# A change to a kernel

A Trainium2 kernel in Tile for eight cores. Each change is traced through the code before it is run; then its result is given, and at the end why.

## The inputs

From the reference program:

~~~python
kernel_name = 'mk_sandwich_d1_jaxref_r4_9164ea'
~~~

The reference program's inputs, by name, type and shape, before any split over the cores:

~~~text
L0_attn_x: bfloat16 [8, 512, 512]
L0_attn_w_qkv: bfloat16 [512, 1536]
L0_attn_w_o: bfloat16 [512, 512]
L0_ffn_ln1_w: bfloat16 [512]
L0_ffn_ln2_w: bfloat16 [512]
L0_ffn_kv_d_w: bfloat16 [512, 128]
L0_ffn_q_d_w: bfloat16 [512, 128]
L0_ffn_k_u_w: bfloat16 [128, 256]
L0_ffn_v_u_w: bfloat16 [128, 512]
L0_ffn_q_u_w: bfloat16 [128, 256]
L0_ffn_rope_k_w: bfloat16 [512, 256]
L0_ffn_rope_q_w: bfloat16 [128, 256]
L0_ffn_o_w: bfloat16 [512, 512]
L0_ffn_sh_gate: bfloat16 [512, 256]
L0_ffn_sh_up: bfloat16 [512, 256]
L0_ffn_sh_down: bfloat16 [256, 512]
L0_ffn_r_gate: bfloat16 [7, 512, 256]
L0_ffn_r_up: bfloat16 [7, 512, 256]
L0_ffn_r_down: bfloat16 [7, 256, 512]
L0_ffn_router_w: bfloat16 [512, 7]
L0_ffn_router_b: bfloat16 [7]
~~~

## The kernel

This version passes the check below.

~~~python
import numpy as np
import ml_dtypes
import concourse.bass as bass
from concourse import mybir
from concourse.libnrt import PhysicalAddress, get_dma_mask_from_physical, logical_to_physical_core_id
AF = mybir.ActivationFunctionType
ALU = mybir.AluOpType
BF = mybir.dt.bfloat16
F32 = mybir.dt.float32
NB = 4
NH = 16
LAT_PE, LAT = 215.0, 130.0
BIAS = {"DVE": 300.0}
SUM_LO, SUM_HI = 2.0 ** -80, 2.0 ** 80
STAGE = {
    "ln1": (0, 1, 2, 3), "qk": (0, 100, 200, 300), "v": (0, 100, 200, 300), "a1": (0, 100, 200, 300),
    "wo": (0, 100, 200, 300), "lat": (0, 100, 200, 300), "a2": (0, 100, 200, 300), "wo2": (0, 100, 200, 300),
    "rt": (0, 100, 200, 300), "moe": (1000, 1100, 1200, 1300),
}
RESERVE = {"g": 2, "gu": 1, "y": 1}
class Buf:
    def __init__(self, make, cls=None):
        self.make, self.cls, self.tile, self.slot = make, cls, None, None
        self.writers, self.readers, self.left = [], [], 0
    @property
    def t(self):
        if self.tile is None:
            self.tile = self.make()
        return self.tile
    def __getitem__(self, k):
        return self.t[k]
class Sched:
    def __init__(self, limits):
        self.ops, self.limits = [], limits
    def op(self, eng, dur, reads, writes, fn, prio=0.0):
        if not isinstance(eng, (list, tuple)):
            eng, dur, fn = [eng], [dur], [fn]
        i = len(self.ops)
        preds = set()
        for b in reads:
            preds.update(b.writers)
        for b in writes:
            preds.update(b.readers)
        for b in set(reads) | set(writes):
            b.left += 1
        for b in reads:
            b.readers.append(i)
        for b in writes:
            b.writers.append(i)
        preds.discard(i)
        self.ops.append((eng, dur, preds, list({*reads, *writes}), fn, prio))
        return i
    def run(self, window=120.0):
        ops = self.ops
        n = len(ops)
        succ = [[] for _ in range(n)]
        npred = [len(o[2]) for o in ops]
        for i, o in enumerate(ops):
            for p in o[2]:
                succ[p].append(i)
        ready_t = [0.0] * n
        avail = {i for i in range(n) if npred[i] == 0}
        free = {}
        slots = {c: [0.0] * k for c, k in self.limits.items()}
        banks, used = [0.0] * 8, {"g": 0, "s": 0, "gu": 0, "y": 0}
        order, chosen = [], {}
        while avail:
            cands = []
            res = dict(RESERVE, s=4 if any(b.cls == "s" and b.slot is None for i in avail for b in ops[i][3]) else 0)
            for i in avail:
                eng, dur, preds, bufs, fn, prio = ops[i]
                est = ready_t[i]
                ok, need = True, {}
                for b in bufs:
                    if b.cls is not None and b.slot is None:
                        need[b.cls] = need.get(b.cls, 0) + 1
                for c, k in need.items():
                    sl = slots.get(c, [])
                    if c in used:
                        if c in ("gu", "y"):
                            held = sum(max(used[d], res[d]) for d in used if d != c)
                        else:
                            held = sum(used.values()) - used[c]
                        sl = banks if used[c] + k <= self.limits[c] and held + used[c] + k <= 8 else []
                    if len(sl) < k:
                        ok = False
                        break
                    est = max(est, sorted(sl)[k - 1])
                if ok:
                    k = min(range(len(eng)), key=lambda k: (max(est, free.get(eng[k], 0.0)) + dur[k] + BIAS.get(eng[k], 0.0), k))
                    cands.append((max(est, free.get(eng[k], 0.0)), prio, i, k))
            assert cands, "scheduler deadlock"
            m = min(c[0] for c in cands)
            est, prio, i, k = min((c for c in cands if c[0] <= m + window), key=lambda c: (c[1], c[2]))
            eng, dur, preds, bufs, fn, prio = ops[i]
            eng, dur = eng[k], dur[k]
            chosen[i] = (eng, fn[k])
            avail.discard(i)
            end = est + dur
            free[eng] = end
            order.append((est, len(order), i))
            for b in bufs:
                if b.cls is not None and b.slot is None:
                    sl = banks if b.cls in used else slots[b.cls]
                    sl.remove(min(sl))
                    b.slot = True
                    if b.cls in used:
                        used[b.cls] += 1
                b.left -= 1
                if b.left == 0 and b.cls is not None:
                    (banks if b.cls in used else slots[b.cls]).append(end + LAT)
                    if b.cls in used:
                        used[b.cls] -= 1
            for j in succ[i]:
                pe = ops[j][0][0] == "PE"
                lat = 2000.0 if eng == "SP" else 0.0 if (eng == "PE" and pe) else LAT_PE if eng == "PE" or pe else LAT
                ready_t[j] = max(ready_t[j], end + lat)
                npred[j] -= 1
                if npred[j] == 0:
                    avail.add(j)
        assert len(order) == n, "unreachable operations"
        order.sort()
        self.makespan = max(free.values())
        for _, _, i in order:
            chosen[i][1]()
class Direct:
    def __init__(self):
        self.limits = {}
    def op(self, eng, dur, reads, writes, fn, prio=0.0):
        (fn[0] if isinstance(fn, list) else fn)()
def input_shard_spec():
    return {"L0_attn_x": (("core_a", "core_b", "hbm"), None, None)}
def _tables():
    bf = ml_dtypes.bfloat16
    ident = np.eye(128, dtype=np.float32)
    t = np.arange(512, dtype=np.float32)
    def tab(hd):
        inv = (1.0 / 10000.0 ** (np.arange(0, hd, 2, dtype=np.float32) / hd)).astype(np.float32)
        ang = np.outer(inv, t).astype(np.float32)
        return np.cos(ang), np.sin(ang)
    c, s = tab(32)
    cos1 = np.tile(np.concatenate([c, c], 0), (4, 1))
    sin1 = np.tile(np.concatenate([s, s], 0), (4, 1))
    c, s = tab(16)
    one, zero = np.ones((16, 512), np.float32), np.zeros((16, 512), np.float32)
    cos2 = np.tile(np.concatenate([one, c, c], 0), (4, 1))
    sin2 = np.tile(np.concatenate([zero, s, s], 0), (4, 1))
    p1 = np.zeros((128, 128), np.float32)
    p2 = np.zeros((128, 128), np.float32)
    for h in range(4):
        b = 32 * h
        for i in range(16):
            p1[b + 16 + i, b + i] = -1.0
            p1[b + i, b + 16 + i] = 1.0
        for i in range(8):
            p2[b + 24 + i, b + 16 + i] = -1.0
            p2[b + 16 + i, b + 24 + i] = 1.0
    e = np.zeros((4, 128, 128), np.float32)
    for j in range(8):
        odd, r, c0 = j // 4, 16 * j, 32 * (j % 4) + 16
        for i in range(16):
            e[odd, r + i, c0 + i] = 1.0
        for i in range(8):
            e[2 + odd, r + 8 + i, c0 + i] = -1.0
            e[2 + odd, r + i, c0 + 8 + i] = 1.0
    cosu, sinu = np.tile(np.concatenate([c, c], 0), (8, 1)), np.tile(np.concatenate([s, s], 0), (8, 1))
    small = np.concatenate([ident, p1, p2, *e], 1).astype(bf)
    big = np.concatenate([cos1, sin1, cos2, sin2, cosu, sinu], 1).astype(bf)
    return small, big
def kernel(tc, ins, outs):
    nc = tc.nc
    V, A, G, PE = nc.vector, nc.scalar, nc.gpsimd, nc.tensor
    x_in = ins["L0_attn_x"][0]
    EPS = 1e-5
    SC = float(1.0 / np.sqrt(32.0))
    small_np, big_np = _tables()
    small_d = nc.inline_tensor(small_np, name="c_small")
    big_d = nc.inline_tensor(big_np, name="c_big")
    out = outs[0]
    with (
        tc.sbuf_pool(name="w", bufs=1) as wp,
        tc.sbuf_pool(name="act", bufs=2) as ap,
        tc.sbuf_pool(name="pp", bufs=6) as ppool,
        tc.sbuf_pool(name="al", bufs=1) as al,
        tc.psum_pool(name="ps", bufs=1) as ps,
    ):
        S = Sched({"g": 3, "s": 4, "gu": 4, "y": 2})
        def keep(t):
            b = Buf(None)
            b.tile = t
            return b
        def load(dst, src, bytes_, buf, dst_tile=None):
            S.op("SP", max(385.0, bytes_ / 330.0), [], [buf], lambda: nc.sync.dma_start(out=dst, in_=src), -1000.0)
        x_t = [wp.tile([128, 512], BF, name=f"x{b}") for b in range(NB)]
        small = wp.tile([128, 896], BF, name="small")
        big = al.tile([128, 4, 512], BF, name="big", offset=16384)
        wqkv = [al.tile([128, 4, 512], BF, name=f"wqkv{i}", offset=4096 * i) for i in range(3)]
        wo1 = al.tile([128, 4, 512], BF, name="wo1", offset=20480)
        lnw = wp.tile([128, 2, 4], BF, name="lnw")
        wlat_r = al.tile([128, 4, 256], BF, name="wlat_r", offset=12288)
        wrk_r = al.tile([128, 4, 256], BF, name="wrk_r", offset=14336)
        wku_r = wp.tile([128, 3, 256], BF, name="wku_r")
        wvu = wp.tile([128, 512], BF, name="wvu")
        wo2 = al.tile([128, 4, 512], BF, name="wo2", offset=24576)
        wrt = wp.tile([128, 4, 7], BF, name="wrt")
        rbb = wp.tile([128, 7], BF, name="rbb")
        wgu = [wp.tile([128, 4, 512], BF, name=f"wgu{e}") for e in range(8)]
        wdn = [wp.tile([128, 2, 512], BF, name=f"wdn{e}") for e in range(8)]
        mhalf = wp.tile([128, 2], F32, name="mhalf")
        iota8 = wp.tile([128, 8], F32, name="iota8")
        lnwf = wp.tile([128, 2, 4], F32, name="lnwf")
        vaug = [[wp.tile([128, NH, 33], BF, name=f"vaug{a}_{b}") for b in range(NB)] for a in range(2)]
        wlat = wp.tile([128, 4, 256], BF, name="wlat")
        wrk = al.tile([128, 4, 256], BF, name="wrk", offset=28672)
        tabu = al.tile([128, 2, 512], BF, name="tabu", offset=30720)
        wku = wp.tile([128, NH, 32], BF, name="wku")
        wq2 = wp.tile([128, NH, 32], BF, name="wq2")
        ident, P1, P2 = small[:, 0:128], small[:, 128:256], small[:, 256:384]
        spread = lambda i: small[:, 384 + 128 * i:512 + 128 * i]
        X = [keep(t) for t in x_t]
        SMALL, SMALL2, TAB = keep(small), keep(small), [keep(big), keep(big), keep(tabu)]
        WQKV = [keep(t) for t in wqkv]
        WO1, WO2, WVU, WRT, RBB, LNW = keep(wo1), keep(wo2), keep(wvu), keep(wrt), keep(rbb), keep(lnw)
        WLATR, WRKR, WKUR = keep(wlat_r), keep(wrk_r), [keep(wku_r) for _ in range(3)]
        WLAT, WRK, WKU, WQ2 = keep(wlat), keep(wrk), keep(wku), keep(wq2)
        WGU, WDN = [keep(t) for t in wgu], [keep(t) for t in wdn]
        MHALF, IOTA, LNWF = keep(mhalf), keep(iota8), keep(lnwf)
        VA = [[keep(vaug[a][b]) for b in range(NB)] for a in range(2)]
        K1 = 1024
        wq_v = ins["L0_attn_w_qkv"].rearrange("(k p) c -> p k c", p=128)
        rows = lambda n: ins["L0_ffn_" + n].rearrange("(k p) c -> p k c", p=128)
        load(x_t[0][:], x_in[0:128, :], 128 * K1, X[0])
        load(small[:, 0:256], small_d[:, 0:256], 64 * K1, SMALL)
        load(wqkv[0][:], wq_v[:, :, 0:512], 512 * K1, WQKV[0])
        load(x_t[1][:], x_in[128:256, :], 128 * K1, X[1])
        load(big[:, 0:2, :], big_d[:, 0:1024].rearrange("p (a t) -> p a t", a=2), 256 * K1, TAB[0])
        load(wqkv[1][:], wq_v[:, :, 512:1024], 512 * K1, WQKV[1])
        load(x_t[2][:], x_in[256:384, :], 128 * K1, X[2])
        load(wqkv[2][:], wq_v[:, :, 1024:1536], 512 * K1, WQKV[2])
        load(x_t[3][:], x_in[384:512, :], 128 * K1, X[3])
        load(wo1[:], ins["L0_attn_w_o"].rearrange("(k p) c -> p k c", p=128), 512 * K1, WO1)
        load(lnw[:, 0, :], ins["L0_ffn_ln1_w"].rearrange("(k p) -> p k", p=128), 1, LNW)
        load(lnw[:, 1, :], ins["L0_ffn_ln2_w"].rearrange("(k p) -> p k", p=128), 1, LNW)
        load(wlat_r[:, :, 0:128], rows("kv_d_w"), 128 * K1, WLATR)
        load(wlat_r[:, :, 128:256], rows("q_d_w"), 128 * K1, WLATR)
        load(wrk_r[:], rows("rope_k_w"), 256 * K1, WRKR)
        load(small[:, 256:896], small_d[:, 256:896], 160 * K1, SMALL2)
        load(tabu[:], big_d[:, 2048:3072].rearrange("p (a t) -> p a t", a=2), 256 * K1, TAB[2])
        for i, n in enumerate(("k_u_w", "q_u_w", "rope_q_w")):
            load(wku_r[:, i, :], ins["L0_ffn_" + n][:, :], 64 * K1, WKUR[i])
        load(big[:, 2:4, :], big_d[:, 1024:2048].rearrange("p (a t) -> p a t", a=2), 256 * K1, TAB[1])
        load(wvu[:], ins["L0_ffn_v_u_w"][:, :], 128 * K1, WVU)
        load(wo2[:], rows("o_w"), 512 * K1, WO2)
        load(wrt[:], rows("router_w"), 8 * K1, WRT)
        load(rbb[:], ins["L0_ffn_router_b"][:].partition_broadcast(128), 1, RBB)
        for e in range(8):
            gs, us, ds_ = ((ins["L0_ffn_sh_" + n] if e == 0 else ins["L0_ffn_r_" + n][e - 1]) for n in ("gate", "up", "down"))
            load(wgu[e][:, :, 0:256], gs.rearrange("(k p) c -> p k c", p=128), 256 * K1, WGU[e])
            load(wgu[e][:, :, 256:512], us.rearrange("(k p) c -> p k c", p=128), 256 * K1, WGU[e])
            load(wdn[e][:], ds_.rearrange("(k p) c -> p k c", p=128), 256 * K1, WDN[e])
        both = ["DVE", "Pool"]
        def pool(dur, reads, writes, fn, prio):
            S.op("Pool", dur, reads, writes, fn, prio)
        pool(60, [], [MHALF], lambda: G.memset(mhalf[:], -0.5), -1)
        warm = wp.tile([128, 512], BF, name="warm")
        WARM = keep(warm)
        S.op("DVE", 200, [], [WARM], lambda: V.memset(warm[:], 0.0), -5)
        pwarm = Buf(lambda: ps.tile([128, 512], F32, name="pwarm", tag="bank", bufs=8), "g")
        for _ in range(8):
            S.op("PE", 427, [WARM], [pwarm], lambda: PE.matmul(pwarm[:], warm[:, 0:128], warm[:], start=True, stop=True), -5)
        for a in range(2):
            for b in range(NB):
                pool(80, [], [VA[a][b]], lambda t=vaug[a][b]: G.memset(t[:, :, 32:33], 1.0), 50 + 200 * a + 10 * b)
        pool(300, [], [WKU], lambda: G.memset(wku[:, :, 16:32], 0.0), 60)
        pool(200, [], [IOTA], lambda: G.iota(iota8[:], pattern=[[1, 8]], base=0, channel_multiplier=0,
                                             allow_small_or_imprecise_dtypes=True), 300)
        pool(100, [LNW], [LNWF], lambda: G.tensor_copy(lnwf[:], lnw[:]), 60)
        for k in range(4):
            S.op(both, [200, 894], [WLATR, LNWF], [WLAT], [lambda k=k, E=E: E.tensor_scalar(
                wlat[:, k, :], wlat_r[:, k, :], lnwf[:, 0, k:k + 1], None, op0=ALU.mult) for E in (V, G)], 70)
        for k in range(4):
            S.op(both, [200, 894], [WRKR, LNWF], [WRK], [lambda k=k, E=E: E.tensor_scalar(
                wrk[:, k, :], wrk_r[:, k, :], lnwf[:, 0, k:k + 1], None, op0=ALU.mult) for E in (V, G)], 80)
        for i, (dst, B, o0) in enumerate(((wku, WKU, 0), (wq2, WQ2, 0), (wq2, WQ2, 16))):
            S.op(both, [150, 336], [WKUR[i]], [B], [lambda i=i, dst=dst, o0=o0, E=E: E.tensor_copy(
                dst[:, :, o0:o0 + 16], wku_r[:, i, :].rearrange("p (h c) -> p h c", h=NH)) for E in (V, G)], 85)
        tri = wp.tile([128, 128], BF, name="tri")
        TRI = keep(tri)
        pool(60, [], [TRI], lambda: G.memset(tri[:], 1.0), 55)
        pool(240, [TRI], [TRI], lambda: G.affine_select(
            tri[:], tri[:], pattern=[[1, 128]], base=0, channel_multiplier=-1, compare_op=ALU.is_ge, fill=0.0), 55)
        GROUP = {"xT": ("T4", 6), "a1_oTs": ("T4", 6), "a2_oTs": ("T4", 6), "yT": ("T4", 6),
                 "xn": ("TK", 5), "hn": ("TK", 5), "o": ("TK", 5), "QT": ("QT", 5), "QT2": ("QT", 5)}
        def sb(name, shape, dt, bufs):
            pool = ppool if name.startswith("pt") else ap
            tag, bufs = GROUP.get(name, (name, bufs))
            S.limits.setdefault(tag, bufs)
            return Buf(lambda: pool.tile(list(shape), dt, name=name, tag=tag, bufs=bufs), tag)
        def pst(name, cls, shape=(128, 512), dt=F32):
            return Buf(lambda: ps.tile(list(shape), dt, name=name, tag="bank", bufs=8), cls)
        def per_block(name, shape, dt):
            return [keep(wp.tile(shape, dt, name=f"{name}{b}")) for b in range(NB)]
        KT = per_block("KT", [128, 4, 128], BF), per_block("KTb", [128, 4, 128], BF)
        U = per_block("U", [128, 512], F32)
        CSH = per_block("CSH", [128, 1], F32)
        H = per_block("H", [128, 512], F32)
        HT = per_block("HT", [128, 4, 128], BF)
        WT = per_block("WT", [128, 8], BF)
        OUT = [keep(wp.tile([128, 520 if b == 2 else 512], BF, name=f"OUT{b}")) for b in range(NB)]
        REC = wp.tile([128, 2, NB, NH], F32, name="REC")
        RB, SAFE = [], False
        def rstd_of(src, sl, scale, bias, name, prio):
            t = sb(name + "_t", [128, 1], F32, 4)
            r = sb(name + "_r", [128, 1], F32, 4)
            S.op(both, [75, 151], [src], [t], [lambda E=E: E.tensor_scalar(
                t[:], src[:, sl], scale, bias, op0=ALU.mult, op1=ALU.add) for E in (V, G)], prio)
            S.op("Pool", 510, [t, MHALF], [r], lambda: G.tensor_tensor(r[:], t[:], mhalf[:, 0:1], op=ALU.pow), prio)
            return r
        def stats(src, name, prio):
            st = sb(name + "_st", [128, 6], F32, 4)
            mv = sb(name + "_mv", [128, 2], F32, 4)
            S.op("DVE", 602, [src], [st], lambda: V.bn_stats(st[:], src[:]), prio)
            S.op("DVE", 75, [st], [mv], lambda: V.bn_aggr(mv[:], st[:]), prio)
            return mv
        def transpose4(src, name, prio, flat=lambda t: t[:]):
            pt = pst(name, "g", (128, 4, 128), BF)
            def f():
                for k in range(4):
                    PE.transpose(pt[:, k, :], flat(src)[:, 128 * k:128 * (k + 1)], ident)
            S.op("PE", 264, [src, SMALL], [pt], f, prio)
            return pt
        def copy4(src, name, prio, shape=(128, 4, 128), bufs=4):
            d = sb(name, shape, BF, bufs)
            n = int(np.prod(shape[1:]))
            S.op(["ACT", "DVE"], [50 + n * 0.834, 65 + n * 1.05], [src], [d], [lambda: A.copy(d[:], src[:]), lambda: V.tensor_copy(d[:], src[:])], prio)
            return d
        def rope(pq, a, b, dst, name, prio):
            qb = sb("qb", [128, 4, 128], BF, 4)
            S.op("ACT", 478, [pq], [qb], lambda: A.copy(qb[:], pq[:]), prio)
            pr = pst(name + "_rot", "g", (128, 4, 128))
            S.op("PE", 263, [qb, SMALL if a == 0 else SMALL2], [pr], lambda: PE.matmul(
                pr[:].rearrange("p a t -> p (a t)"), P1 if a == 0 else P2,
                qb[:].rearrange("p a t -> p (a t)"), start=True, stop=True), prio)
            cosb = big[:, 2 * a, 128 * b:128 * (b + 1)].unsqueeze(1).to_broadcast([128, 4, 128])
            sinb = big[:, 2 * a + 1, 128 * b:128 * (b + 1)].unsqueeze(1).to_broadcast([128, 4, 128])
            t1 = sb("t1", [128, 4, 128], BF, 3)
            t2 = sb("t2", [128, 4, 128], BF, 4)
            S.op(both, [335, 1107], [qb, TAB[a]], [t1], [lambda E=E: E.tensor_mul(t1[:], qb[:], cosb) for E in (V, G)], prio)
            S.op("DVE", 602, [pr], [t2], lambda: V.tensor_mul(t2[:], pr[:], sinb), prio)
            S.op("DVE", 335, [t1, t2], [dst], lambda: V.tensor_add(dst[:], t1[:], t2[:]), prio)
        def attention(a, b, q, name, prio):
            nk = b + 1
            nh = {1: 4, 2: 2, 3: 1, 4: 1}[nk]
            ptiles = {}
            if nh == 4:
                groups = [[4 * t + r for t in range(4)] for r in range(4)]
            elif nh == 2:
                groups = [[4 * t + r for t in (2 * th, 2 * th + 1)] for th in range(2) for r in range(4)]
            else:
                groups = [[h] for h in range(NH)]
            o = sb("o", [128, NH, 32], BF, 4)
            def scores(quad):
                sps = [pst("s", "s", (128, nh, nk, 128)) for _ in quad]
                def f():
                    for i in range(nh):
                        for kb in range(nk):
                            for hs, sp in zip(quad, sps):
                                t, r = hs[i] // 4, hs[i] % 4
                                PE.matmul(sp[:, i, kb, :], KT[a][kb][32 * r:32 * r + 32, t, :],
                                          q[32 * r:32 * r + 32, t, :], start=True, stop=True)
                S.op("PE", 220 + nh * nk * 66, [q] + [KT[a][kb] for kb in range(nk)], sps, f, prio)
                for g0 in (0, 2):
                    pt = sb("pt", [128, 2 * nh, nk, 128], BF, 8)
                    def mask(lo, m, pt=pt):
                        d = lambda: pt[:, lo:lo + m, b, :]
                        S.op(both, [70 + m * 66, 124 + m * 114], [pt, TRI], [pt], [
                            lambda: V.tensor_mul(d(), d(), tri[:].unsqueeze(1).to_broadcast([128, m, 128])),
                            lambda: G.affine_select(d(), d(), pattern=[[0, m], [1, 128]], base=0,
                                                    channel_multiplier=-1, compare_op=ALU.is_ge, fill=0.0)], prio)
                    for j in range(2):
                        hs, sp = quad[g0 + j], sps[g0 + j]
                        S.op("ACT", 52 + nh * nk * 107, [sp], [pt], lambda pt=pt, sp=sp, j=j: A.activation(
                            pt[:, nh * j:nh * (j + 1), :, :], sp[:], AF.Exp, scale=SC), prio)
                        for i, h in enumerate(hs):
                            ptiles[h] = (pt, nh * j + i)
                        if nh > 1:
                            mask(nh * j, nh)
                    if nh == 1:
                        mask(0, 2)
            def safe_scores(hs, pt, i0):
                for i, h in enumerate(hs):
                    t, r = h // 4, h % 4
                    sp = pst("ss", "s", (128, nk, 128))
                    for kb in range(nk):
                        PE.matmul(sp[:, kb, :], q[32 * r:32 * r + 32, t, :], KT[a][kb][32 * r:32 * r + 32, t, :],
                                  start=True, stop=True)
                    sf, p = sb("f", [128, nk, 128], F32, 1), sb("sq", [128, nk, 128], BF, 1)
                    m = sb("ms", [128, 1], F32, 4)
                    A.copy(sf[:], sp[:])
                    G.affine_select(sf[:, b, :], sf[:, b, :], pattern=[[-1, 128]], base=0, channel_multiplier=1,
                                    compare_op=ALU.is_ge, fill=-3.0e38)
                    V.reduce_max(m[:], sf[:], axis=mybir.AxisListType.XY)
                    V.tensor_scalar(m[:], m[:], -SC, None, op0=ALU.mult)
                    A.activation(p[:], sf[:], AF.Exp, scale=SC, bias=m[:])
                    tp = pst("sT", "g", (128, nk, 128), BF)
                    for kb in range(nk):
                        PE.transpose(tp[:, kb, :], p[:, kb, :], ident)
                    V.tensor_copy(pt[:, i0 + i, :, :], tp[:])
                    ptiles[h] = (pt, i0 + i)
            def pv(po, h):
                pt, i = ptiles[h]
                def f():
                    for kb in range(nk):
                        PE.matmul(po[:, h % 8, :], pt[:, i, kb, :], VA[a][kb][:, h, :],
                                  start=(kb == 0), stop=(kb == nk - 1))
                S.op("PE", nk * 28, [pt] + [VA[a][kb] for kb in range(nk)], [po], f, prio)
            def norm(po, hf):
                rec = REC[:, a, b, 8 * hf:8 * hf + 8]
                rb = Buf(None)
                RB.append(rb)
                S.op("DVE", 115, [po], [rb], lambda: V.reciprocal(rec, po[:, :, 32]), prio)
                S.op("DVE", 335, [po, rb], [o], lambda: V.tensor_mul(
                    o[:, 8 * hf:8 * hf + 8, :], po[:, :, 0:32], rec.unsqueeze(2).to_broadcast([128, 8, 32])), prio)
            per_half = len(groups) // 2
            for hf in range(2):
                if nh == 4:
                    todo = groups if hf == 0 else []
                else:
                    todo = groups[hf * per_half:(hf + 1) * per_half]
                for i in range(0, len(todo), 4):
                    if SAFE:
                        for g0 in (i, i + 2):
                            pt = sb("pt", [128, 2 * nh, nk, 128], BF, 8)
                            for j in range(2):
                                safe_scores(todo[g0 + j], pt, nh * j)
                    else:
                        scores(todo[i:i + 4])
                po = pst(name + "_po", "g", (128, 8, 33))
                for j in range(8):
                    pv(po, 8 * hf + j)
                norm(po, hf)
            pt4 = transpose4(o, name + "_oT", prio, flat=lambda t: t[:].rearrange("p h d -> p (h d)"))
            return copy4(pt4, name + "_oTs", prio)
        def proj512(lhs, w, W, name, prio):
            pp = pst(name, "g")
            def f(k0):
                for k in (k0, k0 + 1):
                    PE.matmul(pp[:], lhs[:, k, :], w[:, k, :], start=(k == 0), stop=(k == 3))
            S.op("PE", 526, [lhs, W], [pp], lambda: f(0), prio)
            S.op("PE", 526, [lhs, pp], [pp], lambda: f(2), prio)
            return pp
        def vcopy(pv, a, b, prio):
            S.op(["ACT", "DVE"], [478, 602], [pv], [VA[a][b]], [lambda f=f: f(
                VA[a][b][:, :, 0:32], pv[:].rearrange("p (h d) -> p h d", h=NH)) for f in (A.copy, V.tensor_copy)], prio)
        def pr(stage, b):
            return STAGE[stage][b]
        def chain(b):
            prio = pr("ln1", b)
            mv = stats(X[b], "ln1", prio)
            r = rstd_of(mv, slice(1, 2), 1.0, EPS, "ln1", prio)
            xn = sb("xn", [128, 512], BF, 4)
            S.op("DVE", 323, [X[b], mv, r], [xn], lambda: V.tensor_scalar(
                xn[:], X[b][:], mv[:, 0:1], r[:], op0=ALU.subtract, op1=ALU.mult), prio)
            xT = copy4(transpose4(xn, "xT_p", prio), "xT", prio)
            prio = pr("qk", b)
            def qk(pq, i, t):
                def f():
                    for k in range(4):
                        PE.matmul(pq[:, t, :], wqkv[i][:, k, 128 * t:128 * (t + 1)], xT[:, k, :],
                                  start=(k == 0), stop=(k == 3))
                S.op("PE", 264, [xT, WQKV[i]], [pq], f, prio)
            QT = sb("QT", [128, 4, 128], BF, 4)
            for i, dst in ((0, QT), (1, KT[0][b])):
                pq = pst("pq", "g", (128, 4, 128))
                for t in range(4):
                    qk(pq, i, t)
                rope(pq, 0, b, dst, "r1", prio)
            prio = pr("v", b)
            vcopy(proj512(xT, wqkv[2], WQKV[2], "pv", prio), 0, b, prio)
            prio = pr("a1", b)
            oT = attention(0, b, QT, "a1", prio)
            prio = pr("wo", b)
            pa = proj512(oT, wo1, WO1, "pa", prio)
            mva = stats(pa, "lna", prio)
            ra = rstd_of(mva, slice(1, 2), 1.0, EPS, "lna", prio)
            S.op("DVE", 663, [pa, ra, X[b]], [U[b]], lambda: V.scalar_tensor_tensor(
                U[b][:], pa[:], ra[:], X[b][:], op0=ALU.mult, op1=ALU.add), prio)
            S.op("Pool", 150, [mva, ra], [CSH[b]], lambda: G.tensor_mul(CSH[b][:], mva[:, 0:1], ra[:]), prio + 50)
            mv2 = stats(U[b], "ln2", prio)
            t2, r2 = sb("t2v", [128, 2], F32, 4), sb("r2v", [128, 2], F32, 4)
            S.op("Pool", 150, [mv2], [t2], lambda: G.tensor_scalar(t2[:, 1:2], mv2[:, 1:2], 1.0 + EPS, EPS * EPS, op0=ALU.mult, op1=ALU.add), prio)
            S.op("Pool", 150, [mv2], [t2], lambda: G.tensor_scalar(t2[:, 0:1], mv2[:, 1:2], 1.0, EPS, op0=ALU.mult, op1=ALU.add), prio)
            S.op("Pool", 510, [t2, MHALF], [r2], lambda: G.tensor_tensor(r2[:], t2[:], mhalf[:], op=ALU.pow), prio)
            y = sb("y", [128, 512], BF, 4)
            S.op("DVE", 396, [U[b], mv2, r2], [y], lambda: V.tensor_scalar(
                y[:], U[b][:], mv2[:, 0:1], r2[:, 1:2], op0=ALU.subtract, op1=ALU.mult), prio)
            irms = sb("irms", [128, 1], F32, 4)
            S.op("Pool", 150, [t2, r2], [irms], lambda: G.tensor_mul(irms[:], t2[:, 1:2], r2[:, 1:2]), prio + 50)
            S.op("Pool", 150, [irms, r2], [irms], lambda: G.tensor_mul(irms[:], irms[:], r2[:, 0:1]), prio + 50)
            yT = copy4(transpose4(y, "yT_p", prio), "yT", prio)
            prio = pr("lat", b)
            pl = pst("pl", "g", (128, 2, 128))
            def latf(j):
                for k in range(4):
                    PE.matmul(pl[:, j, :], wlat[:, k, 128 * j:128 * (j + 1)], yT[:, k, :],
                              start=(k == 0), stop=(k == 3))
            for j in range(2):
                S.op("PE", 264, [yT, WLAT], [pl], (lambda j=j: latf(j)), prio)
            lat = copy4(pl, "lat", prio, (128, 2, 128))
            pu = pst("pku", "g", (128, 2, 128))
            def kr(u):
                for k in range(4):
                    PE.matmul(pu[:, u, :], wrk[:, k, 128 * u:128 * (u + 1)], yT[:, k, :], start=(k == 0), stop=(k == 3))
            for u in range(2):
                S.op("PE", 264, [yT, WRK], [pu], (lambda u=u: kr(u)), prio)
            tu = [sb(f"t{i}u", [128, 2, 128], BF, 2) for i in range(2)]
            for i in range(2):
                S.op("DVE", 335, [pu, TAB[2]], [tu[i]], lambda i=i: V.tensor_mul(
                    tu[i][:], pu[:], tabu[:, i, 128 * b:128 * (b + 1)].unsqueeze(1).to_broadcast([128, 2, 128])), prio)
            pk = pst("pk2", "g", (128, 4, 128))
            def kf():
                for t in range(4):
                    PE.matmul(pk[:, t, :], wku[:, 4 * t:4 * t + 4, :].rearrange("p h c -> p (h c)"), lat[:, 0, :],
                              start=True, stop=False)
                    for i in range(2):
                        PE.matmul(pk[:, t, :], spread(2 * i + t % 2), tu[i][:, t // 2, :], start=False, stop=(i == 1))
            S.op("PE", 792, [lat, WKU, SMALL2, *tu], [pk], kf, prio)
            S.op(["ACT", "DVE"], [478, 602], [pk], [KT[1][b]], [lambda: A.copy(KT[1][b][:], pk[:]),
                                                             lambda: V.tensor_copy(KT[1][b][:], pk[:])], prio)
            pq2 = pst("pq2", "g", (128, 4, 128))
            def qf():
                for t in range(4):
                    PE.matmul(pq2[:, t, :], wq2[:, 4 * t:4 * t + 4, :].rearrange("p h c -> p (h c)"), lat[:, 1, :],
                              start=True, stop=True)
            S.op("PE", 264, [lat, WQ2], [pq2], qf, prio)
            QT2 = sb("QT2", [128, 4, 128], BF, 4)
            rope(pq2, 1, b, QT2, "r2q", prio)
            pv2 = pst("pv2", "g")
            S.op("PE", 263, [lat, WVU], [pv2], lambda: PE.matmul(pv2[:], lat[:, 0, :], wvu[:], start=True, stop=True), prio)
            vcopy(pv2, 1, b, prio)
            prio = pr("a2", b)
            oT2 = attention(1, b, QT2, "a2", prio)
            prio = pr("wo2", b)
            po = proj512(oT2, wo2, WO2, "po2", prio)
            S.op("DVE", 663, [y, irms, po], [H[b]], lambda: V.scalar_tensor_tensor(
                H[b][:], y[:], irms[:], po[:], op0=ALU.mult, op1=ALU.add), prio)
            sq, ms = sb("sq", [128, 512], BF, 1), sb("ms", [128, 1], F32, 4)
            S.op("ACT", 620, [H[b]], [sq, ms], lambda: A.activation(sq[:], H[b][:], AF.Square, accum_out=ms[:]), prio)
            rr = rstd_of(ms, slice(0, 1), 1.0 / 512.0, EPS, "rms2", prio)
            hn = sb("hn", [128, 512], BF, 4)
            S.op("DVE", 396, [H[b], rr], [hn], lambda: V.tensor_scalar(hn[:], H[b][:], rr[:], None, op0=ALU.mult), prio)
            ht = transpose4(hn, "hT_p", prio)
            S.op("DVE", 602, [ht, LNWF], [HT[b]], lambda: V.tensor_mul(
                HT[b][:], ht[:], lnwf[:, 1, :].unsqueeze(2).to_broadcast([128, 4, 128])), prio)
            prio = pr("rt", b)
            prt = pst("prt", "g", (128, 7))
            def rf():
                for k in range(4):
                    PE.matmul(prt[:], HT[b][:, k, :], wrt[:, k, :], start=(k == 0), stop=(k == 3))
            S.op("PE", 110, [HT[b], WRT], [prt], rf, prio)
            z, s = sb("z", [128, 7], F32, 4), sb("sig", [128, 8], F32, 4)
            m8, i8 = sb("m8", [128, 8], F32, 4), sb("i8", [128, 8], mybir.dt.uint32, 4)
            i8f, den = sb("i8f", [128, 2], F32, 4), sb("den", [128, 1], F32, 4)
            w2, wn = sb("w2", [128, 2, 8], F32, 4), sb("wn", [128, 2], F32, 4)
            S.op("DVE", 76, [prt, RBB], [z], lambda: V.tensor_add(z[:], prt[:], rbb[:]), prio)
            S.op("ACT", 99, [z], [z], lambda: A.activation(z[:], z[:], AF.Exp, scale=-1.0), prio)
            S.op("DVE", 72, [z], [z], lambda: V.tensor_scalar(z[:], z[:], 1.0, None, op0=ALU.add), prio)
            S.op("Pool", 30, [], [s], lambda: G.memset(s[:, 7:8], -1.0), prio)
            S.op("DVE", 113, [z], [s], lambda: V.reciprocal(s[:, 0:7], z[:]), prio)
            S.op("DVE", 77, [s], [m8], lambda: V.max(m8[:], s[:]), prio)
            S.op("DVE", 77, [s, m8], [i8], lambda: V.max_index(i8[:], m8[:], s[:]), prio)
            S.op("DVE", 130, [m8], [den], lambda: V.tensor_scalar(den[:], m8[:, 0:1], m8[:, 1:2], 16.0, op0=ALU.add, op1=ALU.mult), prio)
            S.op("DVE", 75, [den], [den], lambda: V.reciprocal(den[:], den[:]), prio)
            S.op("DVE", 130, [m8, den], [wn], lambda: V.tensor_scalar(wn[:], m8[:, 0:2], den[:], None, op0=ALU.mult), prio)
            S.op("Pool", 125, [i8], [i8f], lambda: G.tensor_copy(i8f[:], i8[:, 0:2]), prio)
            for j in range(2):
                S.op("Pool", 363, [i8f, wn, IOTA], [w2], (lambda j=j: G.tensor_scalar(
                    w2[:, j, :], iota8[:], i8f[:, j:j + 1], wn[:, j:j + 1], op0=ALU.is_equal, op1=ALU.mult)), prio)
            S.op("Pool", 157, [w2], [WT[b]], lambda: G.tensor_add(WT[b][:], w2[:, 0, :], w2[:, 1, :]), prio)
        def moe(b):
            prio = pr("moe", b)
            WB = sb("WB", [128, 8, 128], BF, 2)
            S.op("Pool", 80, [], [WB], lambda: G.memset(WB[:, 0, :], 1.0 / 16.0), prio)
            def wbc(lo, n):
                pw = pst("pw", "g", (128, n, 128))
                def f():
                    for j in range(n):
                        PE.matmul(pw[:, j, :], WT[b][:, lo + j:lo + j + 1].to_broadcast([128, 128]), ident,
                                  start=True, stop=True)
                S.op("PE", 66 * n, [WT[b]], [pw], f, prio)
                S.op("ACT", 50 + 107 * n, [pw], [WB], lambda: A.copy(WB[:, 1 + lo:1 + lo + n, :], pw[:]), prio)
            py = pst("py", "y")
            def gate_up(e0, n):
                pg, pu = pst("pg", "gu", (128, n, 2, 128)), pst("pu", "gu", (128, n, 2, 128))
                def proj(dst, i, o0):
                    for j in range(2):
                        for k in range(4):
                            PE.matmul(dst[:, i, j, :], wgu[e0 + i][:, k, o0 + 128 * j:o0 + 128 * (j + 1)], HT[b][:, k, :],
                                      start=(k == 0), stop=(k == 3))
                th, sg = sb("th", [128, n, 2, 128], F32, 2), sb("sg", [128, n, 2, 128], BF, 4)
                for i in range(n):
                    S.op("PE", 528, [HT[b], WGU[e0 + i]], [pg], (lambda i=i: proj(pg, i, 0)), prio)
                S.op("ACT", 52 + n * 214, [pg], [th], lambda: A.activation(th[:], pg[:], AF.Tanh, scale=0.5), prio)
                S.op("DVE", 60 + n * 300, [th, pg], [sg], lambda: V.scalar_tensor_tensor(
                    sg[:], th[:], 1.0, pg[:], op0=ALU.add, op1=ALU.mult), prio)
                S.op(both, [68 + n * 134, 140 + n * 484], [sg, WB], [sg], [lambda E=E: E.tensor_mul(
                    sg[:], sg[:], WB[:, e0:e0 + n, :].unsqueeze(2).to_broadcast([128, n, 2, 128])) for E in (V, G)], prio)
                for i in range(n):
                    S.op("PE", 528, [HT[b], WGU[e0 + i]], [pu], (lambda i=i: proj(pu, i, 256)), prio)
                S.op("DVE", 65 + n * 270, [sg, pu], [sg], lambda: V.tensor_mul(sg[:], sg[:], pu[:]), prio)
                return sg
            def down(hh, e0, n):
                def dn(i):
                    for j in range(2):
                        PE.matmul(py[:], hh[:, i, j, :], wdn[e0 + i][:, j, :], start=(e0 + i == 0 and j == 0),
                                  stop=(e0 + i == 7 and j == 1))
                for i in range(n):
                    S.op("PE", 526, [hh, WDN[e0 + i]], [py], (lambda i=i: dn(i)), prio)
            for lo, n in ((0, 4), (4, 3)):
                wbc(lo, n)
            steps = [(0, 2), (2, 2), (4, 2), (6, 2)] if b < NB - 1 else [(0, 2), (2, 2), (4, 2), (6, 1), (7, 1)]
            for e0, n in steps:
                down(gate_up(e0, n), e0, n)
            f, fu = sb("f", [128, 512], F32, 1), sb("fu", [128, 512], F32, 1)
            S.op("DVE", 602, [py, H[b]], [f], lambda: V.tensor_add(f[:], py[:], H[b][:]), prio)
            mv = stats(f, "lnf", prio)
            r = rstd_of(mv, slice(1, 2), 1.0, EPS, "lnf", prio)
            S.op("DVE", 663, [f, r, U[b]], [fu], lambda: V.scalar_tensor_tensor(
                fu[:], f[:], r[:], U[b][:], op0=ALU.mult, op1=ALU.add), prio)
            cc = sb("cc", [128, 1], F32, 2)
            S.op("Pool", 150, [mv, r], [cc], lambda: G.tensor_mul(cc[:], mv[:, 0:1], r[:]), prio)
            S.op("Pool", 150, [cc, CSH[b]], [cc], lambda: G.tensor_add(cc[:], cc[:], CSH[b][:]), prio)
            S.op("DVE", 396, [fu, cc, f], [OUT[b]], lambda: V.tensor_scalar(OUT[b][:, 0:512], fu[:], cc[:], None, op0=ALU.subtract), prio)
        def check():
            c = sb("fu", [128, 128], F32, 1)
            cnt, bad = sb("cnt", [128, 1], F32, 1), sb("badp", [128, 1], BF, 1)
            flat = REC[:].rearrange("p a b h -> p (a b h)")
            S.op("DVE", 200, RB, [c], lambda: V.tensor_scalar(c[:], flat, 1.0 / SUM_HI, None, op0=ALU.is_ge), 900)
            S.op("DVE", 250, [c], [c], lambda: V.scalar_tensor_tensor(
                c[:], flat, 1.0 / SUM_LO, c[:], op0=ALU.is_le, op1=ALU.mult), 900)
            S.op("DVE", 200, [c], [cnt], lambda: V.reduce_sum(cnt[:], c[:], axis=mybir.AxisListType.X), 900)
            S.op("DVE", 75, [cnt], [bad], lambda: V.tensor_scalar(bad[:], cnt[:], 127.5, None, op0=ALU.is_lt), 900)
            pb = pst("pbad", "g", (128, 1))
            S.op("PE", 66, [bad, ONES], [pb], lambda: PE.matmul(pb[:], ones[:], bad[:], start=True, stop=True), 900)
            S.op("DVE", 75, [pb], [OUT[2]], lambda: V.tensor_copy(OUT[2][:, 512:520], pb[:].to_broadcast([128, 8])), 900)
        ones = wp.tile([128, 128], BF, name="ones")
        ONES = keep(ones)
        pool(60, [], [ONES], lambda: G.memset(ones[:], 1.0), 300)
        for b in range(NB):
            chain(b)
        check()
        for b in range(NB):
            moe(b)
        with tc.manual_schedule():
            S.run()
        def landing():
            return [al.tile([128, 8, 520 if b == 2 else 512], BF, name=f"every{b}", offset=(0, 8192, 24576, 16384)[b])
                    for b in range(NB)]
        def store(b, src):
            nc.sync.dma_start(out=out[:, 128 * b:128 * (b + 1), :].rearrange("r p d -> p r d"), in_=src[:, :, 0:512])
        def broadcast(cc, every, b):
            cc.remote_dma_broadcast_einops(every[b][:], OUT[b][:], remote_sem=cc.sems[b], repeat="R p f -> S p R f")
        def gather(direct):
            every = landing()
            nbc = NB - 1 if direct else NB
            with tc.collective(replica_groups=[list(range(8))], shared_outs=[t[:] for t in every], sems=NB) as cc:
                for b in range(nbc):
                    broadcast(cc, every, b)
                for b in range(nbc):
                    cc.wait_inc(cc.sems[b], 16, acquire=[every[b][:]])
                for b in range(nbc):
                    store(b, every[b])
                if direct:
                    for arm in tc.SwitchCoreId([mybir.EngineType.Pool, mybir.EngineType.SP]):
                        rank = arm.logical % 8
                        phys = lambda r: logical_to_physical_core_id(arm.logical - rank + r, arm.node_id_4)
                        root = phys(0)
                        mask = lambda r: get_dma_mask_from_physical(phys(r), root)
                        pa = PhysicalAddress.from_phys(root, node_id=arm.node_id_4)
                        cc.remote_dma(every[3][:, rank, :], OUT[3][:], remote_sem=cc.sems[3], pid=pa.pnc,
                                      routing_id=pa.rid, dma_engine_mask=mask(rank))
                        if rank == 0:
                            cc.wait_inc(cc.sems[3], sum(bin(mask(r)).count("1") for r in range(8)), acquire=[every[3][:]])
                            store(3, every[3])
            return every[2]
        last = gather(True)
        fsum, fint = wp.tile([128, 1], F32, name="fsum"), wp.tile([128, 1], mybir.dt.int32, name="fint")
        V.reduce_sum(fsum[:], last[:, :, 512], axis=mybir.AxisListType.X)
        V.tensor_copy(fint[:], fsum[:])
        unsafe = nc.values_load(fint[0:1, 0:1], min_val=0, max_val=1024)
        with tc.If(unsafe > 0):
            S, SAFE = Direct(), True
            wqkv = [al.tile([128, 4, 512], BF, name=f"wqkv{i}", offset=4096 * i) for i in range(3)]
            wrk_r = al.tile([128, 4, 256], BF, name="wrk_r", offset=14336)
            big = al.tile([128, 4, 512], BF, name="big", offset=16384)
            wo1 = al.tile([128, 4, 512], BF, name="wo1", offset=20480)
            wo2 = al.tile([128, 4, 512], BF, name="wo2", offset=24576)
            wrk = al.tile([128, 4, 256], BF, name="wrk", offset=28672)
            tabu = al.tile([128, 2, 512], BF, name="tabu", offset=30720)
            for i in range(3):
                nc.sync.dma_start(out=wqkv[i][:], in_=wq_v[:, :, 512 * i:512 * (i + 1)])
            nc.sync.dma_start(out=wrk_r[:], in_=rows("rope_k_w"))
            nc.sync.dma_start(out=big[:], in_=big_d[:, 0:2048].rearrange("p (a t) -> p a t", a=4))
            nc.sync.dma_start(out=tabu[:], in_=big_d[:, 2048:3072].rearrange("p (a t) -> p a t", a=2))
            nc.sync.dma_start(out=wo1[:], in_=ins["L0_attn_w_o"].rearrange("(k p) c -> p k c", p=128))
            nc.sync.dma_start(out=wo2[:], in_=rows("o_w"))
            for k in range(4):
                V.tensor_scalar(wrk[:, k, :], wrk_r[:, k, :], lnwf[:, 0, k:k + 1], None, op0=ALU.mult)
            for b in range(NB):
                chain(b)
            for b in range(NB):
                moe(b)
            gather(False)
~~~

## The check

Each version is built for the chip and then run in the instruction-level simulator with its race detector on. The run must end, and the outputs must be finite and agree with the reference within bounds. A version can fail by a data race, a semaphore race, a deadlock, NaN or inf, wrong values, a read of memory that it has not written, or a refusal by the build. The simulator fills memory that was never written with NaN and refuses most reads of bytes that still belong to an earlier tile. Tile gives a tile its slot at its first write; tiles of one tag take their slots in the order in which the code first writes them, while other ready work may be reordered; a deadlock over slots is found when the kernel is built. The race detector takes semaphore waits and drains, with what follows from them, as order. Queue order serves between TensorE's matmuls and transposes, except in the row-tile case below; on another engine it does not order a compute instruction's write after an earlier compute instruction's read, whatever the distance. It also counts as data races, when nothing orders them, two engines on one PSUM bank and 32-partition quadrant, reads included; two matmuls from different row tiles of one tiling mode into one bank and quadrant; and two Pool instructions in which different Q7 cores both read or both write the same 16 partitions, the cores being counted from each operand's start partition. A wait on an engine's compute instruction covers its earlier compute instructions. Most reads of SBUF or PSUM bytes last written under another tensor's name are refused, padding included.

## Change 1, to the kernel above

~~~diff
--- before.py
+++ after.py
@@ -677,7 +677,7 @@
                         root = phys(0)
                         mask = lambda r: get_dma_mask_from_physical(phys(r), root)
                         pa = PhysicalAddress.from_phys(root, node_id=arm.node_id_4)
-                        cc.remote_dma(every[3][:, rank, :], OUT[3][:], remote_sem=cc.sems[3], pid=pa.pnc,
+                        cc.remote_dma(every[3][:, rank, 0:128], OUT[3][:, 0:128], remote_sem=cc.sems[3], pid=pa.pnc,
                                       routing_id=pa.rid, dma_engine_mask=mask(rank))
                         if rank == 0:
                             cc.wait_inc(cc.sems[3], sum(bin(mask(r)).count("1") for r in range(8)), acquire=[every[3][:]])
~~~

### Trace

1. The diff has one hunk. In the `direct` arm of `gather`, `cc.remote_dma(every[3][:, rank, :], OUT[3][:], ...)` becomes `cc.remote_dma(every[3][:, rank, 0:128], OUT[3][:, 0:128], ...)`. It touches the SBUF landing tile `every[3]`, the source tile `OUT[3]`, and the semaphore `cc.sems[3]`. The mask, the wait count and the store lines are unchanged.

2. Shapes. `OUT[3]` is `[128, 512]` BF, since only b == 2 gets 520 columns. `every[3]` is `[128, 8, 512]` BF at offset 16384 of pool `al`. The old transfer moved 512 elements (1024 bytes) per partition into slot `rank`; the new one moves 128 elements (256 bytes). Source and destination are both `[128, 128]`, same dtype, with a contiguous last dim and partitions in dim 0. Both operands are legal, and both start at column 0, so alignment holds: slot `rank` starts at 16384 + 1024·rank.

3. Semaphore. Is the count dependent on bytes? The wait is `sum(bin(mask(r)).count("1") for r in range(8))`, the number of engines in each sender's mask. The Trainium skill's DMA page says each participating engine's last descriptor posts the increment. The send's engines are given by its mask, which is the same before and after, so the engine split does not change with the row length. Each sender r still contributes popcount(mask(r)), and rank 0 waits for the same total. The wait can be met and is not short; no hang arises here.

4. Which bytes of `every[3]` are written on rank 0? Sender 0 writes `[:, 0, 0:128]`, sender 3 writes `[:, 3, 0:128]`, sender 7 writes `[:, 7, 0:128]`. Columns 128 to 511 of each of the eight slots get no write under the name `every3`. In bytes per partition, slot 0 receives 16384..16639 and leaves 16640..17407 unwritten; slot 7 receives 23552..23807 and leaves 23808..24575.

5. Who reads them? After the wait, rank 0 runs `store(3, every[3])`, which is `in_=src[:, :, 0:512]` to `out[:, 384:512, :]`. It reads all 512 columns of each slot, so 384 of 512 columns per slot are read without having been written by the gather.

6. Could another line fill them? `landing()` only makes tiles. `broadcast` runs for `nbc = 3`, so b = 0, 1, 2 only, into `every[0]` at offset 0, `every[1]` at 8192 and `every[2]` at 24576. `every[2]` spans 8·520·2 = 8320 bytes, ending at 32896, so it does not reach 16384..24575. No memset touches `every[3]`. The `acquire=[every[3][:]]` argument names the whole tile as received, yet it moves no data.

7. What do those bytes hold? The range 16384..24575 earlier belonged to `big` (16384..20479) and `wo1` (20480..24575). Both were loaded by DMA in full: `big[:, 0:2, :]` and `big[:, 2:4, :]`, and `wo1[:]`. So the leftover columns are not NaN but old cos/sin tables and w_o weights, last written under other tensor names. The check states that most reads of bytes last written under another tensor's name are refused.

8. Would the values be seen first instead? The store itself is the read, ahead of any output comparison. If the read were let through, out rows 384..511, columns 128..511, would hold table and weight values: finite and wrong. Whether `acquire` on the whole tile, or `shared_outs`, re-labels the bytes as `every3` is not in the printed lines; that is the one route by which wrong values rather than a refused read would come first.

9. Other places. The `tc.If(unsafe > 0)` path calls `gather(False)` with full broadcasts of all four blocks, but it runs only if the sums fall out of range; with ordinary inputs `unsafe` is 0 and nothing rewrites the output. `last` is `every[2]`, whose column 512 still arrives by broadcast, so the check flag is unaffected. A shorter source read of `OUT[3]` adds no race, since it is a subset of the earlier range.

10. Forecast: the fault is certain on every schedule, because 384 columns per slot reach `store(3, ...)` without a write by the transfer. It should be met at rank 0's store as a read of bytes still belonging to `big` and `wo1`; wrong values in the last 128 rows are the second possibility.

Verdict before the run: it reads memory that it has not written, or goes out of bounds (chance of passing: 2 in 100).

### Result

The version read memory that it had not written, or went out of bounds.

~~~text
concourse.bass_interp.WorkerFailure: Worker process crashed during simulation: 1 (exit code 1)
Worker 1 raised RuntimeError: Attempt to read data for sbuf tensor every3_3020 (id: 400) accessed memory that's potentially conflicting with
- big_114 (line 196, id: 11)
- wo1_118 (line 198, id: 15)
~~~

## Trying a fix

Steps 5 and 7 found this fault: worker 1's message names every3_3020 read over bytes of big_114 and wo1_118, the columns 128 to 511 that nobody sends. The repair must deliver those columns by a second send per core, and rank 0 must count both sends.

~~~diff
--- before.py
+++ after.py
@@ -680,6 +680,8 @@
                         cc.remote_dma(every[3][:, rank, 0:128], OUT[3][:, 0:128], remote_sem=cc.sems[3], pid=pa.pnc,
                                       routing_id=pa.rid, dma_engine_mask=mask(rank))
+                        cc.remote_dma(every[3][:, rank, 128:512], OUT[3][:, 128:512], remote_sem=cc.sems[3], pid=pa.pnc,
+                                      routing_id=pa.rid, dma_engine_mask=mask(rank))
                         if rank == 0:
-                            cc.wait_inc(cc.sems[3], sum(bin(mask(r)).count("1") for r in range(8)), acquire=[every[3][:]])
+                            cc.wait_inc(cc.sems[3], 2 * sum(bin(mask(r)).count("1") for r in range(8)), acquire=[every[3][:]])
                             store(3, every[3])
             return every[2]
~~~

The two sends name columns 0:128 and 128:512 of each slot, disjoint and together the whole row, so store(3, every[3]) reads only delivered bytes. Each send adds the bits of its sender's mask, so the total is exactly doubled and no increment is left uncounted. The new risk is that two sends in one arm on one semaphore are handled otherwise than one; the printed broadcasts show no such case, but nothing printed forbids it. Chance of passing: 88 in 100.

The patched version passed the check.

The run confirms that sends of columns 0:128 and 128:512, with the doubled count, give `store(3, every[3])` bytes that it may read and values that agree; it was not run on a chip. The patch cures the fault. It keeps the narrow send but adds a second one per core, so the 384 columns per slot that the change left out are sent again, and the single wait lets no part be stored before both have landed. It does not test `gather(False)` under `unsafe > 0`.

## Why change 1 failed

The check's rule that most reads of bytes last written under another tensor's name are refused decides the case. The wait was no shield: `acquire=[every[3][:]]` delays the store until the count arrives and writes nothing. Before the change the full-row send protected the store, because each sender rewrote all 512 columns of its slot under the landing tile's name.

By the code a chip would be harmed: the store would copy leftover table and weight bytes to output rows 384 to 511, columns 128 to 511 (not run).

The trace in hindsight. Steps 4 to 7 decided it: unwritten columns, no other writer, and the earlier owners of the bytes. Step 9 holds: `gather(False)` would store all four blocks if taken, but it stands under `unsafe > 0`, and with that 0 it is skipped. The doubt in step 8, whether `acquire` or `shared_outs` re-labels the bytes, is settled: the read was refused, so neither did. Step 3 inferred that a send's count does not depend on its row length. The first result did not settle it; the patched version, whose sends of 128 and 384 columns are each counted as one mask per sender, passed and agrees with it.

To carry over. When a transfer into a landing tile is narrowed, compare the bytes it writes with the bytes that later reads of the tile take, whether the rest holds old buffers or was never written; a wait that acquires the whole tile fills none of them.
